# A change to a kernel

A Trainium2 kernel in raw Bass. Each change is traced through the code before it is run; then its result is given, and at the end why.

## The kernel

This version passes the check below.

~~~python
from contextlib import ExitStack
import numpy as np
import concourse.bass as bass
from concourse import mybir
ALU = mybir.AluOpType
ACT = mybir.ActivationFunctionType
F32 = mybir.dt.float32
F32R = mybir.dt.float32r
I32 = mybir.dt.int32
P = 128
FEATURES = 26
VECTORS = FEATURES + 1
SLOT = 32
QUAD = P // SLOT
GROUPS = 4
JJ = -(-VECTORS // GROUPS)
SUBS = 2
TILE = SUBS * P
BATCHES = 4
BQ = P // QUAD // BATCHES
UPPER1, UPPER2 = 512, 256
M1, M2 = UPPER1 // P, UPPER2 // P
LOOKED_UP = [2, 4, 6, 7, 8]
GATHERED = [f for f in range(FEATURES) if f not in LOOKED_UP]
ORDER = LOOKED_UP + GATHERED + [FEATURES]
NL, NG = len(LOOKED_UP), len(GATHERED)
CHUNKS = 8
HALVES = 2
HC = CHUNKS // HALVES
RING = 2
LB = -(-NL // 2)
GB = -(-(NG + 1) // 4)
BLOCKS = LB + SUBS * GB
TURNED_AFTER_STEP = [[0, 1], [2, 3], [4, 5]]
TURNED_AFTER_BATCH = [[], [], [], [0, 1, 2, 3, 4, 5]]
ACT_SAMPLES, DVE_SAMPLES = (0, 1, 2), (3,)
FREE = 1
BANKS = 2
def gathered_block(u, g):
    return LB + u * GB + g
def looked_up_block(l):
    return l // 2
def ends_block(l):
    return l % 2 == 1 or l == NL - 1
LAST_OF_ROWS = [gathered_block(u, GB - 1) for u in range(SUBS)]
def bank_of(block):
    return block % 2
def blocks_in(bank, blocks=BLOCKS):
    return (blocks - bank + 1) // 2
def bank_uses(t, block):
    return t * blocks_in(bank_of(block)) + blocks_in(bank_of(block), block)
def gathered_vectors(g):
    return range(4 * g, min(4 * g + 4, NG + 1))
STEPS = M1 + M2 + 1
def build_dlrm_tower(nc, ids, looked_ids, dense, tables, small_tables, w1_pairs, w1_dense, b1, w2, b2, w3, eye,
                     row_numbers, out):
    tiles = dense.shape[0] // TILE
    ctx = ExitStack()
    with ctx:
        def sb(name, shape, dt):
            return ctx.enter_context(nc.sbuf_tensor(name, shape, dt))
        def psum(name, shape):
            return ctx.enter_context(nc.psum_tensor(name, shape, F32))
        def sem(name):
            return ctx.enter_context(nc.semaphore(name))
        w1_hi = sb("w1_hi", [P, JJ, UPPER1], F32R)
        w1_lo = sb("w1_lo", [P, JJ, UPPER1], F32R)
        wd_raw = sb("wd_raw", [P, 2, UPPER1], F32)
        w2_raw = sb("w2_raw", [P, M1, UPPER2], F32)
        wd_sum = sb("wd_sum", [P, UPPER1], F32)
        wd_hi = sb("wd_hi", [P, UPPER1], F32R)
        wd_lo = sb("wd_lo", [P, UPPER1], F32R)
        w2_hi = sb("w2_hi", [P, M1, UPPER2], F32R)
        w2_lo = sb("w2_lo", [P, M1, UPPER2], F32R)
        w3_sb = sb("w3_sb", [P, M2], F32)
        b1_sb = sb("b1_sb", [P, M1], F32)
        b2_sb = sb("b2_sb", [P, M2], F32)
        eye_sb = sb("eye_sb", [P, P], F32)
        rown_sb = sb("rown_sb", [P, CHUNKS], F32)
        table_hi = sb("table_hi", [P, NL, CHUNKS, P], F32R)
        table_lo = sb("table_lo", [P, NL, CHUNKS, P], F32R)
        idx = [sb(f"idx{u}", [P, FEATURES], I32) for u in range(SUBS)]
        spread = sb("spread", [P, NL, TILE], I32)
        onehot = sb("onehot", [P, RING, CHUNKS, TILE], F32R)
        rows = [sb(f"rows{u}", [P, NG + 1, P], F32) for u in range(SUBS)]
        vectors = sb("vectors", [P, TILE, SLOT], F32)
        x_hi = sb("x_hi", [P, TILE], F32R)
        x_lo = sb("x_lo", [P, TILE], F32R)
        pairs_hi = sb("pairs_hi", [P, JJ, TILE], F32R)
        pairs_lo = sb("pairs_lo", [P, JJ, TILE], F32R)
        r1_hi = sb("r1_hi", [P, M1, TILE], F32R)
        r1_lo = sb("r1_lo", [P, M1, TILE], F32R)
        work = sb("work", [P, SUBS * JJ * P + (M1 + M2 + 1) * TILE], F32)
        at = SUBS * JJ * P
        pairs = [work[:, u * JJ * P:(u + 1) * JJ * P].rearrange("p (k s) -> p k s", k=JJ)
                 for u in range(SUBS)]
        r1 = work[:, at:at + M1 * TILE].rearrange("p (m s) -> p m s", m=M1)
        r2 = work[:, at + M1 * TILE:at + (M1 + M2) * TILE].rearrange("p (m s) -> p m s", m=M2)
        y = work[0:1, at + (M1 + M2) * TILE:at + (M1 + M2 + 1) * TILE]
        w1_raw = work[:, 0:JJ * UPPER1].rearrange("p (k n) -> p k n", k=JJ)
        stage = vectors[:].rearrange("p s v -> p (s v)")
        one = CHUNKS * P
        in_vectors = [stage[:, i * one:(i + 1) * one] for i in range(2)]
        in_rows = [rows[1][:].rearrange("p v d -> p (v d)")[:, i * one:(i + 1) * one] for i in range(2)]
        in_work = [work[:, i * one:(i + 1) * one] for i in range(NL - 4)]
        table_raw = [x.rearrange("p (c d) -> p c d", c=CHUNKS) for x in in_vectors + in_rows + in_work]
        ps_v = [psum(f"ps_v{b}", [P, 512]) for b in range(2)]
        ps_g = [psum(f"ps_g{b}", [P, BQ, P]) for b in range(2)]
        ps_h = [psum(f"ps_h{b}", [P, 512]) for b in range(2)]
        rown_in = sem("rown_in")
        eye_in = sem("eye_in")
        table_in = [sem(f"table_in{l}") for l in range(NL)]
        small_weights_in = sem("small_weights_in")
        w1_in = sem("w1_in")
        rounded = sem("rounded")
        summed = sem("summed")
        table_split = sem("table_split")
        work_free = sem("work_free")
        weights_split = sem("weights_split")
        w1_split = sem("w1_split")
        pads_zeroed = sem("pads_zeroed")
        idx_in = [sem(f"idx_in{u}") for u in range(SUBS)]
        dense_in = [sem(f"dense_in{u}") for u in range(SUBS)]
        rows_in = [sem(f"rows_in{u}") for u in range(SUBS)]
        rows_used = [sem(f"rows_used{u}") for u in range(SUBS)]
        gathering = sem("gathering")
        spread_in = sem("spread_in")
        onehot_made = sem("onehot_made")
        onehot_used = sem("onehot_used")
        turned = [sem(f"turned{b}") for b in range(2)]
        vectors_out = [sem(f"vectors_out{b}") for b in range(2)]
        x_hi_out = sem("x_hi_out")
        products = [sem(f"products{b}") for b in range(2)]
        act_moved = sem("act_moved")
        dve_moved = sem("dve_moved")
        pairs_hi_out = sem("pairs_hi_out")
        pairs_split = sem("pairs_split")
        layer = [sem(f"layer{b}") for b in range(2)]
        layer_read = [sem(f"layer_read{b}") for b in range(2)]
        r1_split = sem("r1_split")
        stored = sem("stored")
        y_sent = sem("y_sent")
        block = ctx.enter_context(nc.Block())
        @block.sync
        def _(sp):
            def samples(x, n, ahead, u=0, count=TILE):
                return x[ahead * TILE + u * P:, :][bass.ds(n * TILE, count), :]
            def load_spread(n, ahead):
                sp.dma_start(spread[:], looked_ids[:, ahead * TILE:][:, bass.ds(n * TILE, TILE)]
                             .partition_broadcast(P)).then_inc(spread_in, 16)
            def load_idx(n, ahead, u):
                sp.dma_start(idx[u][:], samples(ids, n, ahead, u, P)).then_inc(idx_in[u], 16)
            def load_dense(n, ahead, u):
                sp.dma_start(rows[u][:, NG, :], samples(dense, n, ahead, u, P)).then_inc(dense_in[u], 16)
            def store(n, ahead):
                bank = (STEPS - 1) % 2
                sp.wait_ge(layer_read[bank], n * blocks_in(bank, STEPS)
                           + ((ahead + 1) * blocks_in(bank, STEPS) + FREE))
                sp.dma_start(samples(out, n, ahead).rearrange("b o -> o b"), y).then_inc(stored, 16)
                sp.wait_ge(stored, n * 16 + (ahead + 1) * 16)
                sp.sem_inc(y_sent, 1)
            sp.sem_inc(y_sent, FREE)
            load_idx(0, 0, 0)
            load_spread(0, 0)
            sp.dma_start(rown_sb[:], row_numbers).then_inc(rown_in, 16)
            for l in range(NL):
                sp.dma_start(table_raw[l], small_tables[:, l]).then_inc(table_in[l], 16)
                if l == 1:
                    load_idx(0, 0, 1)
                    sp.dma_start(eye_sb[:], eye).then_inc(eye_in, 16)
                if l == 3:
                    sp.dma_start(wd_raw[:], w1_dense).then_inc(small_weights_in, 16)
                    sp.dma_start(w2_raw[:], w2.rearrange("(k p) n -> p k n", p=P)).then_inc(small_weights_in, 16)
            load_dense(0, 0, 0)
            sp.wait_ge(rows_used[1], FREE)
            load_dense(0, 0, 1)
            sp.wait_ge(work_free, 1)
            sp.dma_start(w1_raw, w1_pairs).then_inc(w1_in, 16)
            def load_next(n, ahead, u):
                sp.wait_ge(rows_in[u], n * (16 * NG) + ahead * (16 * NG))
                load_idx(n, ahead, u)
                sp.wait_ge(rows_used[u], n + (ahead + FREE))
                load_dense(n, ahead, u)
            def load_next_spread(n, ahead):
                sp.wait_ge(onehot_made, n * (NL * HALVES) + ahead * (NL * HALVES))
                load_spread(n, ahead)
            load_next(0, 1, 0)
            load_next_spread(0, 1)
            load_next(0, 1, 1)
            load_next(0, 2, 0)
            load_next_spread(0, 2)
            store(0, 0)
            load_next(0, 2, 1)
            with sp.Fori(0, tiles - 3) as t:
                load_next(t, 3, 0)
                load_next_spread(t, 3)
                store(t, 1)
                load_next(t, 3, 1)
            store(0, tiles - 2)
            store(0, tiles - 1)
        @block.gpsimd
        def _(pool):
            with pool.Fori(0, tiles) as t:
                for u in range(SUBS):
                    pool.wait_ge(idx_in[u], t * 16 + 16)
                    pool.wait_ge(rows_used[u], t + FREE)
                    pool.sem_inc(gathering, 1)
                    for n, f in enumerate(GATHERED):
                        nc.gpsimd.indirect_dma_start(
                            rows[u][:, n, :], None, tables[f],
                            bass.IndirectOffsetOnAxis(ap=idx[u][:, f:f + 1], axis=0),
                        ).then_inc(rows_in[u], 16)
        @block.tensor
        def _(pe):
            def bank_free(t, b):
                pe.wait_ge(vectors_out[bank_of(b)], bank_uses(t, b) + FREE)
            def look_up(t, l):
                b = looked_up_block(l)
                if l % 2 == 0:
                    bank_free(t, b)
                to = ps_v[bank_of(b)][:, (l % 2) * TILE:(l % 2 + 1) * TILE]
                for c in range(CHUNKS):
                    if c % HC == 0:
                        pe.wait_ge(onehot_made, t * (NL * HALVES) + (l * HALVES + c // HC + 1))
                    nc.tensor.matmul(to, table_hi[:, l, c, :], onehot[:, l % RING, c, :], start=c == 0, stop=False)
                    last = nc.tensor.matmul(to, table_lo[:, l, c, :], onehot[:, l % RING, c, :],
                                            start=False, stop=c == CHUNKS - 1)
                    if c % HC == HC - 1:
                        last.then_inc(turned[bank_of(b)] if ends_block(l) and c == CHUNKS - 1 else onehot_used, 1)
            def turn(t, u, some):
                for g in some:
                    if g == 0:
                        pe.wait_ge(rows_in[u], t * (16 * NG) + 16 * NG)
                        pe.wait_ge(dense_in[u], t * 16 + 16)
                    b = gathered_block(u, g)
                    bank_free(t, b)
                    for n, v in enumerate(gathered_vectors(g)):
                        last = nc.tensor.transpose(ps_v[bank_of(b)][:, n * P:(n + 1) * P],
                                                   rows[u][:, v, :], eye_sb[:])
                    last.then_inc(turned[bank_of(b)], 1)
            def vectors_ready(t, u):
                ready = gathered_block(u + 1, 0)
                for bank in range(2):
                    pe.wait_ge(vectors_out[bank], t * blocks_in(bank) + (blocks_in(bank, ready) + FREE))
            def multiply_pairs(t, u, k):
                before = t * (SUBS * BATCHES) + (u * BATCHES + k - 1 + BANKS)
                pe.wait_ge(act_moved, before)
                pe.wait_ge(dve_moved, before)
                for q in range(BQ):
                    s = u * P + (k * BQ + q) * QUAD
                    last = nc.tensor.matmul(
                        ps_g[k % 2][:, q, 0:QUAD * VECTORS],
                        vectors[:, s:s + QUAD, :].rearrange("p s v -> p (s v)"),
                        vectors[:, s:s + QUAD, 0:VECTORS], start=True, stop=True)
                last.then_inc(products[k % 2], 1)
            def tower_step(t, step, terms, m=P):
                bank = step % 2
                pe.wait_ge(layer_read[bank], t * blocks_in(bank, STEPS) + (step // 2 + FREE))
                for n, (stationary, moving) in enumerate(terms):
                    last = nc.tensor.matmul(ps_h[bank][0:m, 0:TILE], stationary, moving,
                                            start=n == 0, stop=n == len(terms) - 1)
                last.then_inc(layer[bank], 1)
            def three(w_hi, w_lo, a_hi, a_lo):
                return [(w_hi, a_hi), (w_lo, a_hi), (w_hi, a_lo)]
            def layer1(t, m):
                if m == 0:
                    pe.wait_ge(pairs_split, t * (SUBS * 2) + SUBS * 2)
                c = slice(m * P, m * P + P)
                terms = three(wd_hi[:, c], wd_lo[:, c], x_hi[:], x_lo[:])
                for k in range(JJ):
                    terms += three(w1_hi[:, k, c], w1_lo[:, k, c], pairs_hi[:, k, :], pairs_lo[:, k, :])
                tower_step(t, m, terms)
            def layer2(t, m):
                if m == 0:
                    pe.wait_ge(r1_split, t * M1 + M1)
                c = slice(m * P, m * P + P)
                terms = []
                for k in range(M1):
                    terms += three(w2_hi[:, k, c], w2_lo[:, k, c], r1_hi[:, k, :], r1_lo[:, k, :])
                tower_step(t, M1 + m, terms)
            def layer3(t):
                for step in range(M1, M1 + M2):
                    pe.wait_ge(layer_read[step % 2], t * blocks_in(step % 2, STEPS) + (step // 2 + 1 + FREE))
                tower_step(t, M1 + M2, [(w3_sb[:, m:m + 1], r2[:, m, :]) for m in range(M2)], m=1)
            for l in range(NL):
                pe.wait_ge(table_split, l + 1)
                look_up(0, l)
            pe.wait_ge(eye_in, 16)
            turn(0, 0, range(GB))
            pe.wait_ge(pads_zeroed, 1)
            vectors_ready(0, 0)
            for k in range(BATCHES):
                multiply_pairs(0, 0, k)
            turn(0, 1, range(GB))
            pe.wait_ge(weights_split, 1)
            with pe.Fori(0, tiles - 1) as t:
                vectors_ready(t, 1)
                for k in range(BATCHES):
                    multiply_pairs(t, 1, k)
                look_up(t + 1, 0)
                look_up(t + 1, 1)
                layer1(t, 0)
                look_up(t + 1, 2)
                layer1(t, 1)
                look_up(t + 1, 3)
                layer1(t, 2)
                layer1(t, 3)
                look_up(t + 1, 4)
                layer2(t, 0)
                turn(t + 1, 0, TURNED_AFTER_STEP[0])
                layer2(t, 1)
                turn(t + 1, 0, TURNED_AFTER_STEP[1])
                layer3(t)
                turn(t + 1, 0, TURNED_AFTER_STEP[2])
                vectors_ready(t + 1, 0)
                for k in range(BATCHES):
                    multiply_pairs(t + 1, 0, k)
                    turn(t + 1, 1, TURNED_AFTER_BATCH[k])
            vectors_ready(tiles - 1, 1)
            for k in range(BATCHES):
                multiply_pairs(tiles - 1, 1, k)
            for m in range(M1):
                layer1(tiles - 1, m)
            for m in range(M2):
                layer2(tiles - 1, m)
            layer3(tiles - 1)
        def block_places(b):
            bank = ps_v[bank_of(b)]
            if b < LB:
                n = min(2, NL - 2 * b)
                return (bank[:, 0:n * TILE].rearrange("p (v s) -> p v s", v=n),
                        vectors[:, :, 2 * b:2 * b + n].rearrange("p s v -> p v s"))
            u, g = divmod(b - LB, GB)
            n, first = len(gathered_vectors(g)), NL + 4 * g
            return (bank[:, 0:n * P].rearrange("p (v s) -> p v s", v=n),
                    vectors[:, u * P:(u + 1) * P, first:first + n].rearrange("p s v -> p v s"))
        def share(u, k, s, g):
            n = len(range(g, VECTORS, GROUPS))
            frm = ps_g[k % 2][SLOT * s:SLOT * s + SLOT, :, s * VECTORS + g:(s + 1) * VECTORS:GROUPS]
            first = k * BQ * QUAD + s
            to = pairs[u][SLOT * g:SLOT * g + SLOT, 0:n, first:first + (BQ - 1) * QUAD + 1:QUAD]
            return to, frm.rearrange("p q j -> p j q")
        @block.scalar
        def _(act):
            def block_out(t, b):
                if bank_of(b) == 0:
                    act.wait_ge(turned[0], bank_uses(t, b) + 1)
                    if b in LAST_OF_ROWS:
                        act.sem_inc(rows_used[LAST_OF_ROWS.index(b)], 1)
                    frm, to = block_places(b)
                    nc.scalar.copy(to, frm).then_inc(vectors_out[0], 1)
            def dense_out(t, u):
                b = gathered_block(u, GB - 1)
                act.wait_ge(vectors_out[bank_of(b)], bank_uses(t, b) + (1 + FREE))
                nc.scalar.copy(x_hi[:, u * P:(u + 1) * P], vectors[:, u * P:(u + 1) * P, VECTORS - 1]
                               ).then_inc(x_hi_out, 1)
            def move(t, u, k):
                act.wait_ge(products[k % 2], t * (SUBS * 2) + (u * 2 + k // 2 + 1))
                for s in ACT_SAMPLES:
                    for g in range(GROUPS):
                        last = nc.scalar.copy(*share(u, k, s, g))
                last.then_inc(act_moved, 1)
            def round_pairs(t, u, h):
                moved = u * BATCHES + (h + 1) * BATCHES // 2 + BANKS
                act.wait_ge(act_moved, t * (SUBS * BATCHES) + moved)
                act.wait_ge(dve_moved, t * (SUBS * BATCHES) + moved)
                a, b = h * P // 2, (h + 1) * P // 2
                nc.scalar.copy(pairs_hi[:, :, u * P + a:u * P + b], pairs[u][:, :, a:b]).then_inc(pairs_hi_out, 1)
            def layer_out(t, step):
                bank = step % 2
                act.wait_ge(layer[bank], t * blocks_in(bank, STEPS) + (step // 2 + 1))
                frm = ps_h[bank][:, 0:TILE]
                if step < M1:
                    bias = b1_sb[:, step:step + 1]
                    nc.scalar.activation(r1[:, step, :], frm, ACT.Relu, bias=bias)
                    last = nc.scalar.activation(r1_hi[:, step, :], frm, ACT.Relu, bias=bias)
                elif step < M1 + M2:
                    m = step - M1
                    last = nc.scalar.activation(r2[:, m, :], frm, ACT.Relu, bias=b2_sb[:, m:m + 1])
                else:
                    act.wait_ge(y_sent, t + FREE)
                    last = nc.scalar.copy(y, ps_h[bank][0:1, 0:TILE])
                last.then_inc(layer_read[bank], 1)
            act.sem_inc(rows_used[0], FREE)
            act.sem_inc(vectors_out[0], FREE)
            act.sem_inc(act_moved, BANKS)
            for bank in range(2):
                act.sem_inc(layer_read[bank], FREE)
            act.dma_start(w3_sb[:], w3).then_inc(small_weights_in, 16)
            act.dma_start(b1_sb[:], b1).then_inc(small_weights_in, 16)
            act.dma_start(b2_sb[:], b2).then_inc(small_weights_in, 16)
            for l in range(NL):
                act.wait_ge(table_in[l], 16)
                nc.scalar.copy(table_hi[:, l], table_raw[l]).then_inc(rounded, 1)
                if l == 1:
                    act.wait_ge(table_split, 2)
                if l == 3:
                    block_out(0, looked_up_block(0))
            act.wait_ge(small_weights_in, 16 * 5)
            nc.scalar.copy(w2_hi[:], w2_raw[:]).then_inc(rounded, 1)
            block_out(0, looked_up_block(4))
            act.wait_ge(w1_in, 16)
            nc.scalar.copy(w1_hi[:], w1_raw).then_inc(rounded, 1)
            for g in range(GB):
                block_out(0, gathered_block(0, g))
            dense_out(0, 0)
            act.wait_ge(summed, 1)
            nc.scalar.copy(wd_hi[:], wd_sum[:]).then_inc(rounded, 1)
            act.wait_ge(pads_zeroed, 2)
            for k in range(BATCHES):
                move(0, 0, k)
                if k % 2:
                    round_pairs(0, 0, k // 2)
            for g in range(GB):
                block_out(0, gathered_block(1, g))
            dense_out(0, 1)
            with act.Fori(0, tiles - 1) as t:
                for k in range(BATCHES):
                    move(t, 1, k)
                    if k % 2:
                        round_pairs(t, 1, k // 2)
                block_out(t + 1, looked_up_block(1))
                for m in range(M1):
                    layer_out(t, m)
                block_out(t + 1, looked_up_block(4))
                for n in range(3):
                    layer_out(t, M1 + n)
                    for g in TURNED_AFTER_STEP[n]:
                        block_out(t + 1, gathered_block(0, g))
                dense_out(t + 1, 0)
                for k in range(BATCHES):
                    move(t + 1, 0, k)
                    if k % 2:
                        round_pairs(t + 1, 0, k // 2)
                    for g in TURNED_AFTER_BATCH[k]:
                        block_out(t + 1, gathered_block(1, g))
                dense_out(t + 1, 1)
            for k in range(BATCHES):
                move(tiles - 1, 1, k)
                if k % 2:
                    round_pairs(tiles - 1, 1, k // 2)
            for step in range(STEPS):
                layer_out(tiles - 1, step)
        @block.vector
        def _(dve):
            def half_used(t, l, h):
                if ends_block(l) and h == HALVES - 1:
                    b = looked_up_block(l)
                    dve.wait_ge(turned[bank_of(b)], bank_uses(t, b) + 1)
                else:
                    dve.wait_ge(onehot_used, t * (NL * HALVES - LB) + (l * HALVES - l // 2 + h + 1))
            def make_onehot(t, l, halves=range(HALVES), first=False):
                for h in halves:
                    if l >= RING:
                        half_used(t, l - RING, h)
                    elif not first:
                        half_used(t - 1, max(i for i in range(NL) if i % RING == l), h)
                    for c in range(h * HC, (h + 1) * HC):
                        last = nc.vector.tensor_scalar(onehot[:, l % RING, c, :], spread[:, l, :], rown_sb[:, c:c + 1],
                                                       None, ALU.is_equal)
                    last.then_inc(onehot_made, 1)
            def block_out(t, b):
                if bank_of(b) == 1:
                    dve.wait_ge(turned[1], bank_uses(t, b) + 1)
                    if b in LAST_OF_ROWS:
                        dve.sem_inc(rows_used[LAST_OF_ROWS.index(b)], 1)
                    frm, to = block_places(b)
                    nc.vector.tensor_copy(to, frm).then_inc(vectors_out[1], 1)
            def dense_out(t, u):
                dve.wait_ge(x_hi_out, t * SUBS + (u + 1))
                nc.vector.tensor_tensor(x_lo[:, u * P:(u + 1) * P], vectors[:, u * P:(u + 1) * P, VECTORS - 1],
                                        x_hi[:, u * P:(u + 1) * P].bitcast(F32), ALU.subtract)
            def move(t, u, k):
                dve.wait_ge(products[k % 2], t * (SUBS * 2) + (u * 2 + k // 2 + 1))
                for s in DVE_SAMPLES:
                    for g in range(GROUPS):
                        last = nc.vector.tensor_copy(*share(u, k, s, g))
                last.then_inc(dve_moved, 1)
            def split_pairs(t, u, h):
                dve.wait_ge(pairs_hi_out, t * (SUBS * 2) + (u * 2 + h + 1))
                a, b = h * P // 2, (h + 1) * P // 2
                nc.vector.tensor_tensor(pairs_lo[:, :, u * P + a:u * P + b], pairs[u][:, :, a:b],
                                        pairs_hi[:, :, u * P + a:u * P + b].bitcast(F32), ALU.subtract
                                        ).then_inc(pairs_split, 1)
            def split_r1(t, m):
                dve.wait_ge(layer_read[m % 2], t * blocks_in(m % 2, STEPS) + (m // 2 + 1 + FREE))
                nc.vector.tensor_tensor(r1_lo[:, m, :], r1[:, m, :], r1_hi[:, m, :].bitcast(F32),
                                        ALU.subtract).then_inc(r1_split, 1)
            dve.sem_inc(vectors_out[1], FREE)
            dve.sem_inc(dve_moved, BANKS)
            def split_table(l, done):
                dve.wait_ge(rounded, done)
                nc.vector.tensor_tensor(table_lo[:, l], table_raw[l], table_hi[:, l].bitcast(F32),
                                        ALU.subtract).then_inc(table_split, 1)
            dve.wait_ge(rown_in, 16)
            dve.wait_ge(spread_in, 16)
            make_onehot(0, 0, first=True)
            split_table(0, 1)
            split_table(1, 2)
            make_onehot(0, 1, first=True)
            split_table(2, 3)
            make_onehot(0, 2)
            split_table(3, 4)
            dve.wait_ge(table_split, 4)
            dve.sem_inc(rows_used[1], FREE)
            make_onehot(0, 3)
            split_table(4, 5)
            dve.wait_ge(table_split, 5)
            dve.sem_inc(work_free, 1)
            make_onehot(0, 4)
            block_out(0, looked_up_block(3))
            for g in range(GB):
                block_out(0, gathered_block(0, g))
                if g == 1:
                    nc.vector.memset(vectors[:, :, VECTORS:SLOT], 0.0).then_inc(pads_zeroed, 1)
            dve.wait_ge(small_weights_in, 16 * 5)
            nc.vector.tensor_tensor(wd_sum[:], wd_raw[:, 0, :], wd_raw[:, 1, :], ALU.add).then_inc(summed, 1)
            dve.wait_ge(rounded, NL + 2)
            nc.vector.tensor_tensor(w1_lo[:], w1_raw, w1_hi[:].bitcast(F32), ALU.subtract).then_inc(w1_split, 1)
            dve.wait_ge(w1_split, 1)
            for u in range(SUBS):
                last = nc.vector.memset(pairs[u][SLOT * (GROUPS - 1):P, JJ - 1, :], 0.0)
            last.then_inc(pads_zeroed, 1)
            dense_out(0, 0)
            for k in range(BATCHES):
                move(0, 0, k)
                if k % 2:
                    split_pairs(0, 0, k // 2)
            nc.vector.tensor_tensor(w2_lo[:], w2_raw[:], w2_hi[:].bitcast(F32), ALU.subtract)
            dve.wait_ge(rounded, NL + 3)
            nc.vector.tensor_tensor(wd_lo[:], wd_sum[:], wd_hi[:].bitcast(F32), ALU.subtract).then_inc(weights_split, 1)
            for g in range(GB):
                block_out(0, gathered_block(1, g))
            dense_out(0, 1)
            with dve.Fori(0, tiles - 1) as t:
                dve.wait_ge(spread_in, t * 16 + 32)
                for k in range(BATCHES):
                    move(t, 1, k)
                    if k == 2:
                        split_pairs(t, 1, 0)
                    if k < 3:
                        make_onehot(t + 1, k // HALVES, [k % HALVES])
                split_pairs(t, 1, 1)
                make_onehot(t + 1, 1, [1])
                make_onehot(t + 1, 2)
                split_r1(t, 0)
                make_onehot(t + 1, 3)
                split_r1(t, 1)
                block_out(t + 1, looked_up_block(3))
                make_onehot(t + 1, 4)
                split_r1(t, 2)
                split_r1(t, 3)
                for g in sum(TURNED_AFTER_STEP, []):
                    block_out(t + 1, gathered_block(0, g))
                dense_out(t + 1, 0)
                for k in range(BATCHES):
                    move(t + 1, 0, k)
                    if k == 2:
                        split_pairs(t + 1, 0, 0)
                    for g in TURNED_AFTER_BATCH[k]:
                        block_out(t + 1, gathered_block(1, g))
                split_pairs(t + 1, 0, 1)
                dense_out(t + 1, 1)
            for k in range(BATCHES):
                move(tiles - 1, 1, k)
                if k % 2:
                    split_pairs(tiles - 1, 1, k // 2)
            for m in range(M1):
                split_r1(tiles - 1, m)
def pair_rows():
    row = {}
    at = P + FEATURES
    for i in range(FEATURES):
        row[i, FEATURES] = P + i
        for j in range(i + 1, FEATURES):
            row[i, j] = at
            at += 1
    where = np.full((JJ, GROUPS, SLOT), -1)
    for j in range(VECTORS):
        for i in range(j):
            where[j // GROUPS, j % GROUPS, i] = row[min(ORDER[i], ORDER[j]), max(ORDER[i], ORDER[j])]
    return where.reshape(JJ, P)
def kernel(**inputs):
    import concourse.bacc as bacc
    from concourse.bass_utils import run_bass_kernel_spmd
    a = {k: np.asarray(v) for k, v in inputs.items()}
    where = pair_rows()
    w1 = a["W_top1"]
    w1_pairs = np.zeros((JJ, P, UPPER1), w1.dtype)
    w1_pairs[where >= 0] = w1[where[where >= 0]]
    small = np.zeros((NL, CHUNKS * P, P), np.float32)
    for l, f in enumerate(LOOKED_UP):
        small[l, :len(a[f"tbl_{f}"])] = a[f"tbl_{f}"]
    data = {
        "ids": a["ids"],
        "looked_ids": np.ascontiguousarray(a["ids"][:, LOOKED_UP].T),
        "dense": a["r_dense_features"],
        "small_tables": np.ascontiguousarray(small.reshape(NL, CHUNKS, P, P).transpose(2, 0, 1, 3)),
        "w1_pairs": np.ascontiguousarray(w1_pairs.transpose(1, 0, 2)),
        "w1_dense": np.stack([w1[:P], w1[-P:]], axis=1),
        "b1": np.ascontiguousarray(a["b_top1"].reshape(M1, P).T),
        "w2": a["W_top2"],
        "b2": np.ascontiguousarray(a["b_top2"].reshape(M2, P).T),
        "w3": np.ascontiguousarray(a["W_top3"].reshape(M2, P).T),
        "eye": np.eye(P, dtype=np.float32),
        "row_numbers": np.arange(CHUNKS * P, dtype=np.float32).reshape(CHUNKS, P).T.copy(),
    }
    for f in GATHERED:
        data[f"tbl_{f}"] = a[f"tbl_{f}"]
    nc = bacc.Bacc("TRN2", target_bir_lowering=False, num_devices=1)
    d = {k: nc.dram_tensor(f"in_{k}", v.shape, mybir.dt.from_np(v.dtype), kind="ExternalInput").ap()
         for k, v in data.items()}
    out = nc.dram_tensor("out_y", (a["ids"].shape[0], 1), F32, kind="ExternalOutput").ap()
    build_dlrm_tower(nc, d["ids"], d["looked_ids"], d["dense"], {f: d[f"tbl_{f}"] for f in GATHERED}, d["small_tables"],
                     d["w1_pairs"], d["w1_dense"], d["b1"], d["w2"], d["b2"], d["w3"], d["eye"],
                     d["row_numbers"], out)
    r = run_bass_kernel_spmd(nc, [{f"in_{k}": v for k, v in data.items()}], core_ids=[0])
    return r.results[0]["out_y"]
~~~

## The check

Each version is built for the chip and then run in the instruction-level simulator with its race detector on. The run must end, and the outputs must be finite and agree with the reference within bounds. A version can fail by a data race, a semaphore race, a deadlock, NaN or inf, wrong values, a read of memory that it has not written, or a refusal by the build. The simulator fills memory that was never written with NaN and refuses most reads of bytes that still belong to an earlier tile.

## Change 1, to the kernel above

~~~diff
--- before.py
+++ after.py
@@ -12,15 +12,18 @@
 VECTORS = FEATURES + 1
 SLOT = 32
 QUAD = P // SLOT
-GROUPS = 4
-JJ = -(-VECTORS // GROUPS)
+TWICE = 3
+SECOND = VECTORS
+GROUPS = P // SLOT
+JJ = (VECTORS - TWICE) // GROUPS
+MOVING = VECTORS - 1
 SUBS = 2
 TILE = SUBS * P
 BATCHES = 4
 BQ = P // QUAD // BATCHES
 UPPER1, UPPER2 = 512, 256
 M1, M2 = UPPER1 // P, UPPER2 // P
-LOOKED_UP = [2, 4, 6, 7, 8]
+LOOKED_UP = [2, 4, 6, 7, 8, 10]
 GATHERED = [f for f in range(FEATURES) if f not in LOOKED_UP]
 ORDER = LOOKED_UP + GATHERED + [FEATURES]
 NL, NG = len(LOOKED_UP), len(GATHERED)
@@ -32,7 +35,7 @@
 GB = -(-(NG + 1) // 4)
 BLOCKS = LB + SUBS * GB
 TURNED_AFTER_STEP = [[0, 1], [2, 3], [4, 5]]
-TURNED_AFTER_BATCH = [[], [], [], [0, 1, 2, 3, 4, 5]]
+TURNED_AFTER_BATCH = [[0, 1], [2, 3], [4, 5], []]
 ACT_SAMPLES, DVE_SAMPLES = (0, 1, 2), (3,)
 FREE = 1
 BANKS = 2
@@ -51,6 +54,8 @@
     return t * blocks_in(bank_of(block)) + blocks_in(bank_of(block), block)
 def gathered_vectors(g):
     return range(4 * g, min(4 * g + 4, NG + 1))
+def gathers(g):
+    return min(4 * g + 4, NG) - 4 * g
 STEPS = M1 + M2 + 1
 def build_dlrm_tower(nc, ids, looked_ids, dense, tables, small_tables, w1_pairs, w1_dense, b1, w2, b2, w3, eye,
                      row_numbers, out):
@@ -121,7 +126,7 @@
         pads_zeroed = sem("pads_zeroed")
         idx_in = [sem(f"idx_in{u}") for u in range(SUBS)]
         dense_in = [sem(f"dense_in{u}") for u in range(SUBS)]
-        rows_in = [sem(f"rows_in{u}") for u in range(SUBS)]
+        rows_in = [[sem(f"rows_in{u}_{g}") for g in range(GB)] for u in range(SUBS)]
         rows_used = [sem(f"rows_used{u}") for u in range(SUBS)]
         gathering = sem("gathering")
         spread_in = sem("spread_in")
@@ -130,9 +135,12 @@
         turned = [sem(f"turned{b}") for b in range(2)]
         vectors_out = [sem(f"vectors_out{b}") for b in range(2)]
         x_hi_out = sem("x_hi_out")
+        x_split = sem("x_split")
         products = [sem(f"products{b}") for b in range(2)]
         act_moved = sem("act_moved")
         dve_moved = sem("dve_moved")
+        act_group0 = sem("act_group0")
+        dve_group0 = sem("dve_group0")
         pairs_hi_out = sem("pairs_hi_out")
         pairs_split = sem("pairs_split")
         layer = [sem(f"layer{b}") for b in range(2)]
@@ -177,7 +185,9 @@
             sp.wait_ge(work_free, 1)
             sp.dma_start(w1_raw, w1_pairs).then_inc(w1_in, 16)
             def load_next(n, ahead, u):
-                sp.wait_ge(rows_in[u], n * (16 * NG) + ahead * (16 * NG))
+                for g in range(GB):
+                    if gathers(g):
+                        sp.wait_ge(rows_in[u][g], n * (16 * gathers(g)) + ahead * (16 * gathers(g)))
                 load_idx(n, ahead, u)
                 sp.wait_ge(rows_used[u], n + (ahead + FREE))
                 load_dense(n, ahead, u)
@@ -209,7 +219,7 @@
                         nc.gpsimd.indirect_dma_start(
                             rows[u][:, n, :], None, tables[f],
                             bass.IndirectOffsetOnAxis(ap=idx[u][:, f:f + 1], axis=0),
-                        ).then_inc(rows_in[u], 16)
+                        ).then_inc(rows_in[u][n // 4], 16)
         @block.tensor
         def _(pe):
             def bank_free(t, b):
@@ -229,8 +239,9 @@
                         last.then_inc(turned[bank_of(b)] if ends_block(l) and c == CHUNKS - 1 else onehot_used, 1)
             def turn(t, u, some):
                 for g in some:
-                    if g == 0:
-                        pe.wait_ge(rows_in[u], t * (16 * NG) + 16 * NG)
+                    if gathers(g):
+                        pe.wait_ge(rows_in[u][g], t * (16 * gathers(g)) + 16 * gathers(g))
+                    if g == GB - 1:
                         pe.wait_ge(dense_in[u], t * 16 + 16)
                     b = gathered_block(u, g)
                     bank_free(t, b)
@@ -249,39 +260,47 @@
                 for q in range(BQ):
                     s = u * P + (k * BQ + q) * QUAD
                     last = nc.tensor.matmul(
-                        ps_g[k % 2][:, q, 0:QUAD * VECTORS],
+                        ps_g[k % 2][:, q, 0:QUAD * MOVING],
                         vectors[:, s:s + QUAD, :].rearrange("p s v -> p (s v)"),
-                        vectors[:, s:s + QUAD, 0:VECTORS], start=True, stop=True)
+                        vectors[:, s:s + QUAD, VECTORS - MOVING:VECTORS], start=True, stop=True)
                 last.then_inc(products[k % 2], 1)
-            def tower_step(t, step, terms, m=P):
-                bank = step % 2
-                pe.wait_ge(layer_read[bank], t * blocks_in(bank, STEPS) + (step // 2 + FREE))
-                for n, (stationary, moving) in enumerate(terms):
-                    last = nc.tensor.matmul(ps_h[bank][0:m, 0:TILE], stationary, moving,
-                                            start=n == 0, stop=n == len(terms) - 1)
-                last.then_inc(layer[bank], 1)
-            def three(w_hi, w_lo, a_hi, a_lo):
-                return [(w_hi, a_hi), (w_lo, a_hi), (w_hi, a_lo)]
+            def step_free(t, step):
+                pe.wait_ge(layer_read[step % 2], t * blocks_in(step % 2, STEPS) + (step // 2 + FREE))
+            def three(step, w_hi, w_lo, a_hi, a_lo, first=False, last=False):
+                to = ps_h[step % 2][:, 0:TILE]
+                nc.tensor.matmul(to, w_hi, a_hi, start=first, stop=False)
+                nc.tensor.matmul(to, w_lo, a_hi, start=False, stop=False)
+                return nc.tensor.matmul(to, w_hi, a_lo, start=False, stop=last)
             def layer1(t, m):
+                step_free(t, m)
+                if m == 0:
+                    pe.wait_ge(x_split, t * SUBS + SUBS)
+                c = slice(m * P, m * P + P)
+                three(m, wd_hi[:, c], wd_lo[:, c], x_hi[:], x_lo[:], first=True)
                 if m == 0:
                     pe.wait_ge(pairs_split, t * (SUBS * 2) + SUBS * 2)
+                for k in range(JJ):
+                    last = three(m, w1_hi[:, k, c], w1_lo[:, k, c], pairs_hi[:, k, :], pairs_lo[:, k, :],
+                                 last=k == JJ - 1)
+                last.then_inc(layer[m % 2], 1)
+            def layer2(t, m):
+                step_free(t, M1 + m)
                 c = slice(m * P, m * P + P)
-                terms = three(wd_hi[:, c], wd_lo[:, c], x_hi[:], x_lo[:])
-                for k in range(JJ):
-                    terms += three(w1_hi[:, k, c], w1_lo[:, k, c], pairs_hi[:, k, :], pairs_lo[:, k, :])
-                tower_step(t, m, terms)
-            def layer2(t, m):
-                if m == 0:
-                    pe.wait_ge(r1_split, t * M1 + M1)
-                c = slice(m * P, m * P + P)
-                terms = []
                 for k in range(M1):
-                    terms += three(w2_hi[:, k, c], w2_lo[:, k, c], r1_hi[:, k, :], r1_lo[:, k, :])
-                tower_step(t, M1 + m, terms)
+                    if m == 0:
+                        pe.wait_ge(r1_split, t * M1 + (k + 1))
+                    last = three(M1 + m, w2_hi[:, k, c], w2_lo[:, k, c], r1_hi[:, k, :], r1_lo[:, k, :],
+                                 first=k == 0, last=k == M1 - 1)
+                last.then_inc(layer[(M1 + m) % 2], 1)
             def layer3(t):
-                for step in range(M1, M1 + M2):
+                bank = (M1 + M2) % 2
+                step_free(t, M1 + M2)
+                for m in range(M2):
+                    step = M1 + m
                     pe.wait_ge(layer_read[step % 2], t * blocks_in(step % 2, STEPS) + (step // 2 + 1 + FREE))
-                tower_step(t, M1 + M2, [(w3_sb[:, m:m + 1], r2[:, m, :]) for m in range(M2)], m=1)
+                    last = nc.tensor.matmul(ps_h[bank][0:1, 0:TILE], w3_sb[:, m:m + 1], r2[:, m, :],
+                                            start=m == 0, stop=m == M2 - 1)
+                last.then_inc(layer[bank], 1)
             for l in range(NL):
                 pe.wait_ge(table_split, l + 1)
                 look_up(0, l)
@@ -299,19 +318,12 @@
                     multiply_pairs(t, 1, k)
                 look_up(t + 1, 0)
                 look_up(t + 1, 1)
-                layer1(t, 0)
-                look_up(t + 1, 2)
-                layer1(t, 1)
-                look_up(t + 1, 3)
-                layer1(t, 2)
-                layer1(t, 3)
-                look_up(t + 1, 4)
-                layer2(t, 0)
-                turn(t + 1, 0, TURNED_AFTER_STEP[0])
-                layer2(t, 1)
-                turn(t + 1, 0, TURNED_AFTER_STEP[1])
-                layer3(t)
-                turn(t + 1, 0, TURNED_AFTER_STEP[2])
+                for m in range(M1):
+                    layer1(t, m)
+                    look_up(t + 1, 2 + m)
+                for n in range(3):
+                    turn(t + 1, 0, TURNED_AFTER_STEP[n])
+                    layer2(t, n) if n < M2 else layer3(t)
                 vectors_ready(t + 1, 0)
                 for k in range(BATCHES):
                     multiply_pairs(t + 1, 0, k)
@@ -334,12 +346,22 @@
             n, first = len(gathered_vectors(g)), NL + 4 * g
             return (bank[:, 0:n * P].rearrange("p (v s) -> p v s", v=n),
                     vectors[:, u * P:(u + 1) * P, first:first + n].rearrange("p s v -> p v s"))
+        def second_place(b):
+            n = min(TWICE - 2 * b, 2)
+            if n > 0:
+                return (ps_v[bank_of(b)][:, 0:n * TILE].rearrange("p (v s) -> p v s", v=n),
+                        vectors[:, :, SECOND + 2 * b:SECOND + 2 * b + n].rearrange("p s v -> p v s"))
+        def column(s, j):
+            return s * MOVING + j - (VECTORS - MOVING)
+        def samples_of(k, s):
+            first = k * BQ * QUAD + s
+            return slice(first, first + (BQ - 1) * QUAD + 1, QUAD)
         def share(u, k, s, g):
-            n = len(range(g, VECTORS, GROUPS))
-            frm = ps_g[k % 2][SLOT * s:SLOT * s + SLOT, :, s * VECTORS + g:(s + 1) * VECTORS:GROUPS]
-            first = k * BQ * QUAD + s
-            to = pairs[u][SLOT * g:SLOT * g + SLOT, 0:n, first:first + (BQ - 1) * QUAD + 1:QUAD]
-            return to, frm.rearrange("p q j -> p j q")
+            frm = ps_g[k % 2][SLOT * s:SLOT * s + SLOT, :, column(s, TWICE + g):column(s + 1, 1):GROUPS]
+            return pairs[u][SLOT * g:SLOT * g + SLOT, :, samples_of(k, s)], frm.rearrange("p q j -> p j q")
+        def share_of_first(u, k, s):
+            frm = ps_g[k % 2][SLOT * s:SLOT * s + TWICE, :, column(s, 1):column(s, TWICE)]
+            return pairs[u][0:TWICE, 0:TWICE - 1, samples_of(k, s)], frm.rearrange("p q j -> p j q")
         @block.scalar
         def _(act):
             def block_out(t, b):
@@ -347,6 +369,9 @@
                     act.wait_ge(turned[0], bank_uses(t, b) + 1)
                     if b in LAST_OF_ROWS:
                         act.sem_inc(rows_used[LAST_OF_ROWS.index(b)], 1)
+                    if second_place(b):
+                        frm, to = second_place(b)
+                        nc.scalar.copy(to, frm)
                     frm, to = block_places(b)
                     nc.scalar.copy(to, frm).then_inc(vectors_out[0], 1)
             def dense_out(t, u):
@@ -356,9 +381,14 @@
                                ).then_inc(x_hi_out, 1)
             def move(t, u, k):
                 act.wait_ge(products[k % 2], t * (SUBS * 2) + (u * 2 + k // 2 + 1))
+                for g in range(GROUPS):
+                    for s in ACT_SAMPLES:
+                        last = nc.scalar.copy(*share(u, k, s, g))
+                    if g == 0:
+                        last.then_inc(act_group0, 1)
+                act.wait_ge(act_group0, t * (SUBS * BATCHES) + (u * BATCHES + k + 1))
                 for s in ACT_SAMPLES:
-                    for g in range(GROUPS):
-                        last = nc.scalar.copy(*share(u, k, s, g))
+                    last = nc.scalar.copy(*share_of_first(u, k, s))
                 last.then_inc(act_moved, 1)
             def round_pairs(t, u, h):
                 moved = u * BATCHES + (h + 1) * BATCHES // 2 + BANKS
@@ -394,7 +424,7 @@
                 nc.scalar.copy(table_hi[:, l], table_raw[l]).then_inc(rounded, 1)
                 if l == 1:
                     act.wait_ge(table_split, 2)
-                if l == 3:
+                if l == NL - 1:
                     block_out(0, looked_up_block(0))
             act.wait_ge(small_weights_in, 16 * 5)
             nc.scalar.copy(w2_hi[:], w2_raw[:]).then_inc(rounded, 1)
@@ -406,7 +436,7 @@
             dense_out(0, 0)
             act.wait_ge(summed, 1)
             nc.scalar.copy(wd_hi[:], wd_sum[:]).then_inc(rounded, 1)
-            act.wait_ge(pads_zeroed, 2)
+            act.wait_ge(w1_split, 1)
             for k in range(BATCHES):
                 move(0, 0, k)
                 if k % 2:
@@ -419,14 +449,15 @@
                     move(t, 1, k)
                     if k % 2:
                         round_pairs(t, 1, k // 2)
-                block_out(t + 1, looked_up_block(1))
                 for m in range(M1):
+                    if m % 2 == 0:
+                        block_out(t + 1, m // 2)
                     layer_out(t, m)
-                block_out(t + 1, looked_up_block(4))
+                block_out(t + 1, LB - 1)
                 for n in range(3):
-                    layer_out(t, M1 + n)
                     for g in TURNED_AFTER_STEP[n]:
                         block_out(t + 1, gathered_block(0, g))
+                    layer_out(t, M1 + n)
                 dense_out(t + 1, 0)
                 for k in range(BATCHES):
                     move(t + 1, 0, k)
@@ -464,17 +495,25 @@
                     dve.wait_ge(turned[1], bank_uses(t, b) + 1)
                     if b in LAST_OF_ROWS:
                         dve.sem_inc(rows_used[LAST_OF_ROWS.index(b)], 1)
+                    if second_place(b):
+                        frm, to = second_place(b)
+                        nc.vector.tensor_copy(to, frm)
                     frm, to = block_places(b)
                     nc.vector.tensor_copy(to, frm).then_inc(vectors_out[1], 1)
             def dense_out(t, u):
                 dve.wait_ge(x_hi_out, t * SUBS + (u + 1))
                 nc.vector.tensor_tensor(x_lo[:, u * P:(u + 1) * P], vectors[:, u * P:(u + 1) * P, VECTORS - 1],
-                                        x_hi[:, u * P:(u + 1) * P].bitcast(F32), ALU.subtract)
+                                        x_hi[:, u * P:(u + 1) * P].bitcast(F32), ALU.subtract).then_inc(x_split, 1)
             def move(t, u, k):
                 dve.wait_ge(products[k % 2], t * (SUBS * 2) + (u * 2 + k // 2 + 1))
+                for g in range(GROUPS):
+                    for s in DVE_SAMPLES:
+                        last = nc.vector.tensor_copy(*share(u, k, s, g))
+                    if g == 0:
+                        last.then_inc(dve_group0, 1)
+                dve.wait_ge(dve_group0, t * (SUBS * BATCHES) + (u * BATCHES + k + 1))
                 for s in DVE_SAMPLES:
-                    for g in range(GROUPS):
-                        last = nc.vector.tensor_copy(*share(u, k, s, g))
+                    last = nc.vector.tensor_copy(*share_of_first(u, k, s))
                 last.then_inc(dve_moved, 1)
             def split_pairs(t, u, h):
                 dve.wait_ge(pairs_hi_out, t * (SUBS * 2) + (u * 2 + h + 1))
@@ -505,22 +544,21 @@
             dve.sem_inc(rows_used[1], FREE)
             make_onehot(0, 3)
             split_table(4, 5)
-            dve.wait_ge(table_split, 5)
+            make_onehot(0, 4)
+            split_table(5, 6)
+            dve.wait_ge(table_split, 6)
             dve.sem_inc(work_free, 1)
-            make_onehot(0, 4)
-            block_out(0, looked_up_block(3))
+            make_onehot(0, 5)
+            block_out(0, 1)
             for g in range(GB):
                 block_out(0, gathered_block(0, g))
                 if g == 1:
-                    nc.vector.memset(vectors[:, :, VECTORS:SLOT], 0.0).then_inc(pads_zeroed, 1)
+                    nc.vector.memset(vectors[:, :, SECOND + TWICE:SLOT], 0.0).then_inc(pads_zeroed, 1)
             dve.wait_ge(small_weights_in, 16 * 5)
             nc.vector.tensor_tensor(wd_sum[:], wd_raw[:, 0, :], wd_raw[:, 1, :], ALU.add).then_inc(summed, 1)
             dve.wait_ge(rounded, NL + 2)
             nc.vector.tensor_tensor(w1_lo[:], w1_raw, w1_hi[:].bitcast(F32), ALU.subtract).then_inc(w1_split, 1)
             dve.wait_ge(w1_split, 1)
-            for u in range(SUBS):
-                last = nc.vector.memset(pairs[u][SLOT * (GROUPS - 1):P, JJ - 1, :], 0.0)
-            last.then_inc(pads_zeroed, 1)
             dense_out(0, 0)
             for k in range(BATCHES):
                 move(0, 0, k)
@@ -538,18 +576,13 @@
                     move(t, 1, k)
                     if k == 2:
                         split_pairs(t, 1, 0)
-                    if k < 3:
-                        make_onehot(t + 1, k // HALVES, [k % HALVES])
+                    make_onehot(t + 1, k // HALVES, [k % HALVES])
                 split_pairs(t, 1, 1)
-                make_onehot(t + 1, 1, [1])
-                make_onehot(t + 1, 2)
-                split_r1(t, 0)
-                make_onehot(t + 1, 3)
-                split_r1(t, 1)
-                block_out(t + 1, looked_up_block(3))
-                make_onehot(t + 1, 4)
-                split_r1(t, 2)
-                split_r1(t, 3)
+                for m in range(M1):
+                    make_onehot(t + 1, 2 + m)
+                    split_r1(t, m)
+                    if m == 2:
+                        block_out(t + 1, 1)
                 for g in sum(TURNED_AFTER_STEP, []):
                     block_out(t + 1, gathered_block(0, g))
                 dense_out(t + 1, 0)
@@ -575,10 +608,15 @@
         for j in range(i + 1, FEATURES):
             row[i, j] = at
             at += 1
+    def row_of(i, j):
+        return row[min(ORDER[i], ORDER[j]), max(ORDER[i], ORDER[j])]
     where = np.full((JJ, GROUPS, SLOT), -1)
-    for j in range(VECTORS):
+    for j in range(TWICE, VECTORS):
         for i in range(j):
-            where[j // GROUPS, j % GROUPS, i] = row[min(ORDER[i], ORDER[j]), max(ORDER[i], ORDER[j])]
+            where[(j - TWICE) // GROUPS, (j - TWICE) % GROUPS, i if i >= TWICE else SECOND + i] = row_of(i, j)
+    for j in range(1, TWICE):
+        for i in range(j):
+            where[j - 1, 0, i] = row_of(i, j)
     return where.reshape(JJ, P)
 def kernel(**inputs):
     import concourse.bacc as bacc
~~~

### Trace

1. Diff in order.
   - Constants: `GROUPS`=4, `JJ` 7→6, `MOVING`=26, `NL` 5→6, `NG` 21→20; `LB`=3, `GB`=6, `BLOCKS`=15 stay.
   - `TURNED_AFTER_BATCH` spreads the second-half turns.
   - `rows_in` becomes one semaphore per row group; `load_next`, the gathers and `turn` follow.
   - `x_split`, `act_group0`, `dve_group0` are new.
   - `multiply_pairs` moves slots 1..26.
   - `tower_step` is replaced by `step_free`, `three` and per-layer code.
   - The loop order changes on PE, ACT and DVE.
   - `second_place` writes slots 27..29; `share` and `share_of_first` fill `pairs`.
   - Setup: block 0 goes out later, table 5 is added, `pads_zeroed` loses its second increment.
   - `pair_rows` follows the layout.

2. Space, in bytes per partition: w1 24576, raw small weights 8192, wd trio 6144, w2 8192, small tensors 576, tables 49152, idx 208, spread 6144, onehot 16384, rows 21504, vectors 32768, x 2048, pairs_hi/lo 12288, r1_hi/lo 8192, work 13312. The sum is 209680. The Trainium skill's SBUF page gives about 208 KiB usable; about 3000 remain. PSUM is unchanged: 2 + 4 + 2 banks.

3. Aliases in `work` (3328 floats). `in_work` has two tables in 0..2048, `w1_raw` is 0..3072, and `at`=1536, so `w1_raw` covers `pairs`, `r1` and `r2`. Can tables 4 and 5 be overwritten too early? `dve.wait_ge(table_split, 6)` precedes `work_free`; `split_table(5, 6)` itself waited for `rounded` 6, so both readers are done. `rows[1]` has 2688 floats, holding two tables of 1024.

4. Can ACT or DVE write `pairs` while `w1_raw` is read? ACT now waits `w1_split` 1, set by DVE's subtraction after `rounded` 8 (six tables, w2, w1). DVE waits on its own `w1_split`. The removed memset had filled group 3 of the short last row; now each group has (24-g+3)//4 = 6 columns, so every row is written.

5. Product layout. Column of j is s*26+j-1. `share` for g=0 runs from 26s+2 to 26s+26 step 4, six columns; for g=3 from 26s+5, also six. Their j is 3+g+4k, matching `where[(j-TWICE)//4, (j-TWICE)%4]`. Rows 0..2 are moved to weight rows 27..29, and `second_place` copies vectors 0,1 into 27,28 from block 0 and vector 2 into 29 from block 1; block 2 gives n=-1 and is skipped. `share_of_first` reads j=1,2 and writes group 0, rows 0..2, k=0,1: `where[j-1, 0, i]`. Weights elsewhere are zero and the products are finite.

6. Uninitialised bytes? Slots 30..31 get the memset over all samples, and PE waits `pads_zeroed` 1 before products. Slots 27..29 are written before the instruction that increments `vectors_out`. Slot 26 comes from group 5: `gathered_vectors(5)` is only v=20, the dense row; `first`=26. Nothing unread by a writer remains.

7. Do the two writes of group 0 conflict? ACT's third g=0 copy increments `act_group0`; before `share_of_first` it waits 8t+4u+k+1: 1 at first, 5 for t=0,u=1,k=0, 8t+12 at t+1,u=0,k=3. The PSUM page calls the ScalarE and VectorE queues strict FIFO, and the explicit wait orders the overwrite. DVE has one sample and the same count. ACT reads quadrants 0..2 and DVE quadrant 3, so the shared bank does not collide. PE's reuse waits for `act_moved` and `dve_moved`, now on the final copies.

8. Gathers: groups 0..4 count 64 per tile, group 5 has none and is skipped. Could the next tile's increments fill a wait? Pool needs `rows_used`, given after the last block turned, which follows PE's waits on all five groups. SP reloads `idx` only after all five totals. Full totals only are waited for.

9. Onehot counts. Blocks end at l=1,3,5, so `onehot_used` gains 12-3=9 per tile; half values run 1,2,3,4,5,6,7,8,9, with the three block ends on `turned`. For the next tile l=0 looks to 4 and l=1 to 5; l=5,h=1 waits `turned[0]` at 8t+2, block 2's value.

10. Setup deadlock? PE's `look_up(0, 4)` needs block 0 out, which ACT does after table 5 is copied; that DMA has no wait ahead. DVE makes onehot 4 after look-up 2 and onehot 5 after look-up 3; neither needs block 2. ACT's w1 wait needs only `work_free`, before DVE's block waits. No cycle.

11. Loop deadlock? PE: look-ups 0,1, then layer1(m), look-up 2+m. Onehot 3 follows `split_r1(t,0)`, needing ACT's step 0, issued after block 0 goes out; both are behind PE already. Look-up 4 needs block 0 out: done before step 0. Look-up 5 needs `split_r1(t,2)` and block 1 out, both earlier on PE. Block 4's turn needs block 2, which ACT sends after step 3. Block 6 needs 4, which ACT sends before step 4; block 8 needs 6, before step 5. The orders agree.

12. Second-half turns: blocks 9,10 after k=0; 11 needs 9, sent by DVE after move 0; 12 needs 10 from ACT; 13 and 14 need 11 and 12 after move 1. ACT's rounding needs two DVE moves, done before DVE's `block_out(11)`. Writes go to samples 128..255, products read 0..127.

13. `layer1` starts with x terms: `x_split` 2t+2 covers both halves and, through `x_hi_out`, `x_hi`. Next-tile x writes follow ACT's layer steps. `layer2` waits `r1_split` 4t+k+1 per k. `step_free` at step 6 asks bank 0 for 4t+4, steps 0,2,4. Layer 3 reads `r2` after steps 4 and 5. Each ps_h bank holds one open group at a time.

14. Store: ACT's step 6 waits `y_sent` t+1, and SP's store of tile t needs only steps of tile t; loads for tile t+2 precede the next loop's turns. The length of table 10 is not printed; `small` takes at most 1024 rows.

15. No fault was found. The riskiest access is the overwrite of `pairs` rows 0..2, closed by `act.wait_ge(act_group0, ...)` and its DVE twin. Remaining doubt is the narrow SBUF margin and the unseen table length. The forecast is a pass.

Verdict before the run: it passes the check (chance of passing: 86 in 100).

### Result

The version passed the check.

## Why change 1 passed

A near version failed with a data race:

~~~text
RaceCondition: Single-core race (core 0)
WRITE(work) without proper synchronization with prior op READ(work) which is DVE instruction #62, but this WRITE is only synchronized with DVE instructions through #60.
Prior Instruction I-1781 : DVE TensorTensor wait:S[rounded]>=8 out=[dt.float32r@w1_lo_set:[[3072, 128], [1, 3072]]] in=[dt.float32@work_set:[[3328, 128], [1, 3072]], dt.float32@w1_hi_set:[[3072, 128], [1, 3072]]] op=AluOpType.subtract  update:S[w1_split]++1
Current Instruction I-1785 : DVE TensorCopy wait:S[products0]>=1 out=[dt.float32@work_set+3:[[3328, 32], [128, 6], [4, 8]]] in=[dt.float32@ps_g0_set+98384:[[1024, 32], [4, 6], [128, 8]]] 
~~~

From that version to this one:

~~~diff
--- before.py
+++ after.py
@@ -140,4 +140,6 @@
         act_moved = sem("act_moved")
         dve_moved = sem("dve_moved")
+        act_group0 = sem("act_group0")
+        dve_group0 = sem("dve_group0")
         pairs_hi_out = sem("pairs_hi_out")
         pairs_split = sem("pairs_split")
@@ -380,7 +382,11 @@
             def move(t, u, k):
                 act.wait_ge(products[k % 2], t * (SUBS * 2) + (u * 2 + k // 2 + 1))
+                for g in range(GROUPS):
+                    for s in ACT_SAMPLES:
+                        last = nc.scalar.copy(*share(u, k, s, g))
+                    if g == 0:
+                        last.then_inc(act_group0, 1)
+                act.wait_ge(act_group0, t * (SUBS * BATCHES) + (u * BATCHES + k + 1))
                 for s in ACT_SAMPLES:
-                    for g in range(GROUPS):
-                        nc.scalar.copy(*share(u, k, s, g))
                     last = nc.scalar.copy(*share_of_first(u, k, s))
                 last.then_inc(act_moved, 1)
@@ -501,7 +507,11 @@
             def move(t, u, k):
                 dve.wait_ge(products[k % 2], t * (SUBS * 2) + (u * 2 + k // 2 + 1))
+                for g in range(GROUPS):
+                    for s in DVE_SAMPLES:
+                        last = nc.vector.tensor_copy(*share(u, k, s, g))
+                    if g == 0:
+                        last.then_inc(dve_group0, 1)
+                dve.wait_ge(dve_group0, t * (SUBS * BATCHES) + (u * BATCHES + k + 1))
                 for s in DVE_SAMPLES:
-                    for g in range(GROUPS):
-                        nc.vector.tensor_copy(*share(u, k, s, g))
                     last = nc.vector.tensor_copy(*share_of_first(u, k, s))
                 last.then_inc(dve_moved, 1)
@@ -549,4 +559,5 @@
             dve.wait_ge(rounded, NL + 2)
             nc.vector.tensor_tensor(w1_lo[:], w1_raw, w1_hi[:].bitcast(F32), ALU.subtract).then_inc(w1_split, 1)
+            dve.wait_ge(w1_split, 1)
             dense_out(0, 0)
             for k in range(BATCHES):
~~~

The place most easily broken is the reuse of `work`. `w1_raw` covers its floats 0 to 3072, and `pairs[0]` (floats 0 to 768) and `pairs[1]` (768 to 1536) lie inside those bytes. DVE reads `w1_raw` in the `w1_lo` subtraction, and its first `move(0, 0, 0)` copy then writes `pairs[0]`. `dve.wait_ge(w1_split, 1)`, between them, makes DVE wait for the subtraction's own increment.

In the kernel before the change that wait stood ahead of the memset of `pairs`. The change deletes the memset and keeps the wait, so the wait now guards the moves.

The near version lacks the line. Its message names READ(work) by I-1781, the `w1_lo` subtract, and WRITE(work) by I-1785, a TensorCopy to `work_set+3`: sample 3, group 0, of the first move. I-1785 waits only for `products0`. PE's `multiply_pairs` waits for nothing that follows the subtraction, so the write was ordered after DVE only through #60, while the read is #62.

The rule comes from the message: program order on DVE does not order a later write after an earlier read. The Trainium skill's vector page measured only a read after a write without a wait, so harm on the chip from this write after read is not shown (not run). ACT's moves are held by `act.wait_ge(w1_split, 1)`.

The trace in hindsight. The forecast was right. Step 4 decided it: it sets the `pairs` writes against the `w1_raw` read and closes them with "DVE waits on its own `w1_split`", the line whose absence gave the near version's race. Step 15 ranks the `act_group0` overwrite as riskiest instead; the near message names no such pair.

Step 10 is false in "needs only `work_free`": before the w1 DMA, SP also waits `rows_used[1]`, which DVE increments before `work_free`. The conclusion of no cycle stands.

The recounted numbers hold: 209680 bytes with about 3000 left, six columns per group, 9 `onehot_used` per tile, 64 per gather group. The pass settles both open doubts of step 15, the SBUF margin and, for the inputs run, the unprinted length of table 10.

To carry over. When a change deletes an instruction that stood behind a same-engine wait, check whether later instructions on that engine still write the memory which the wait protected, and keep the wait if they do.
